# LSTM kernel: half-major gate layout, one more Strassen-Winograd quad, and split banks for the last four steps

A Trainium2 kernel in Tile, reviewed for correctness before it was run.

## The reference

~~~python
import numpy as np
import jax
import jax.numpy as jnp
def _softmax(x, axis=-1):
    return jax.nn.softmax(x, axis=axis)
def _gelu(x):
    return jax.nn.gelu(x, approximate=True)
def _silu(x):
    return jax.nn.silu(x)
def _sigmoid(x):
    return jax.nn.sigmoid(x)
def _layernorm(x, axis=-1, eps=1e-05):
    m = jnp.mean(x, axis=axis, keepdims=True)
    v = jnp.var(x, axis=axis, keepdims=True)
    return (x - m) / jnp.sqrt(v + eps)
def _scatter_add(tgt, idx, src, axis=0):
    return tgt.at[idx].add(src)
def _segment_sum(src, seg, n):
    return jax.ops.segment_sum(src, seg, n)
kernel_name = 'mk_cond_resid_d1_seqx_r2_26c2ff'
def setup_inputs(seed: int=0):
    np.random.seed(seed)
    _w = jnp.asarray
    def _rec_inputs():
        import jax
        import jax.numpy as jnp
        _rk = jax.random.key(seed)
        x = -0.000125 + 0.9999 * jax.random.normal(jax.random.fold_in(_rk, 1), (32, 512, 512), jnp.float32)
        _lenS = 512 - jax.random.randint(jax.random.fold_in(_rk, 7), (32,), 0, max(1, 512 // 4) + 1, jnp.int32)
        _lenS2 = 512 - jax.random.randint(jax.random.fold_in(_rk, 8), (32,), 0, max(1, 512 // 4) + 1, jnp.int32)
        cond_1024 = -0.00493535 + 1.00056 * jax.random.normal(jax.random.fold_in(_rk, 11), (32, 512), jnp.float32)
        return (x, cond_1024)
    x, cond_1024 = _rec_inputs()
    def _L0_cond_setup():
        import jax, jax.numpy as jnp
        import numpy as np
        import math
        N, T, D, H = (64, 256, 512, 512)
        def lstm_forward(x, h0, Wx, Wh, b):
            Hd = h0.shape[1]
            xW = jnp.einsum('ntd,dg->ntg', x, Wx) + b
            c0 = jnp.zeros_like(h0)
            def step(carry, xw_t):
                prev_h, prev_c = carry
                a = xw_t + prev_h @ Wh
                i = jax.nn.sigmoid(a[:, :Hd])
                f = jax.nn.sigmoid(a[:, Hd:2 * Hd])
                o = jax.nn.sigmoid(a[:, 2 * Hd:3 * Hd])
                g = jnp.tanh(a[:, 3 * Hd:])
                next_c = f * prev_c + i * g
                next_h = o * jnp.tanh(next_c)
                return ((next_h, next_c), next_h)
            (_, _), hs = jax.lax.scan(step, (h0, c0), jnp.swapaxes(xW, 0, 1))
            return jnp.swapaxes(hs, 0, 1)
        key = jax.random.key(seed)
        k1, k2, k3, k4 = jax.random.split(key, 4)
        x = jax.random.normal(k1, (N, T, D), dtype=jnp.float32)
        h0 = jax.random.normal(k2, (N, H), dtype=jnp.float32)
        Wx = jax.random.normal(k3, (D, 4 * H), dtype=jnp.float32) / math.sqrt(D)
        Wh = jax.random.normal(k4, (H, 4 * H), dtype=jnp.float32) / math.sqrt(H)
        b = jnp.zeros((4 * H,), dtype=jnp.float32)
        return {'x': x, 'h0': h0, 'Wx': Wx, 'Wh': Wh, 'b': b}
    _L0_cond_all = _L0_cond_setup()
    _L0_cond_in = {k: v for k, v in _L0_cond_all.items() if k in ('Wx', 'Wh', 'b')}
    del _L0_cond_all
    return {'x': x, 'cond_1024': cond_1024, 'L0_cond_Wx': _L0_cond_in['Wx'], 'L0_cond_Wh': _L0_cond_in['Wh'], 'L0_cond_b': _L0_cond_in['b']}
def reference(x, cond_1024, L0_cond_Wx, L0_cond_Wh, L0_cond_b):
    import jax
    import jax.numpy as jnp
    def _L0_cond_ref(x, h0, Wx, Wh, b):
        import jax, jax.numpy as jnp
        import numpy as np
        import math
        N, T, D, H = (64, 256, 512, 512)
        def lstm_forward(x, h0, Wx, Wh, b):
            Hd = h0.shape[1]
            xW = jnp.einsum('ntd,dg->ntg', x, Wx) + b
            c0 = jnp.zeros_like(h0)
            def step(carry, xw_t):
                prev_h, prev_c = carry
                a = xw_t + prev_h @ Wh
                i = jax.nn.sigmoid(a[:, :Hd])
                f = jax.nn.sigmoid(a[:, Hd:2 * Hd])
                o = jax.nn.sigmoid(a[:, 2 * Hd:3 * Hd])
                g = jnp.tanh(a[:, 3 * Hd:])
                next_c = f * prev_c + i * g
                next_h = o * jnp.tanh(next_c)
                return ((next_h, next_c), next_h)
            (_, _), hs = jax.lax.scan(step, (h0, c0), jnp.swapaxes(xW, 0, 1))
            return jnp.swapaxes(hs, 0, 1)
        return lstm_forward(x, h0, Wx, Wh, b)
    x = x + _L0_cond_ref(x, cond_1024, L0_cond_Wx, L0_cond_Wh, L0_cond_b)
    return x
_drawn_inputs = setup_inputs
def setup_inputs(seed=0):
    import zlib
    import numpy as np
    out = dict(_drawn_inputs(seed))
    spreads = {'L0_cond_b': (0.0, 0.1)}
    factors = {}
    for name, (base, spread) in spreads.items():
        noise = np.random.default_rng([zlib.crc32(name.encode()), seed]).standard_normal(out[name].shape)
        drawn = base * np.exp(spread * noise) if base else spread * noise
        out[name] = jnp.asarray(drawn.astype(out[name].dtype))
    for name, factor in factors.items():
        out[name] = (out[name] * factor).astype(out[name].dtype)
    return out
~~~

## The kernel before

This version passed the check below.

~~~python
from contextlib import ExitStack
import concourse.bass as bass
import concourse.tile as tile
from concourse import mybir
from concourse._compat import with_exitstack
F32 = mybir.dt.float32
AF = mybir.ActivationFunctionType
PSUM = bass.MemoryType.PSUM
P = 128
B = 32
T = 512
NJ = 4
G = 4
TC = 8
NCHUNK = T // TC
FIRST = 2
LAST = T // 4 - 2
LEAD = 11
BEGIN = {1: 0, 5: 1, 6: 3, 7: 6, 2: 7, 3: 7, 4: 9}
WINDOWS = T + LEAD
@with_exitstack
def kernel_body(
    ctx: ExitStack,
    tc: tile.TileContext,
    x: bass.AP,
    h0: bass.AP,
    wx: bass.AP,
    wh: bass.AP,
    bias: bass.AP,
    out: bass.AP,
):
    nc = tc.nc
    const = ctx.enter_context(tc.tile_pool(name="const", bufs=1))
    xpool = ctx.enter_context(tc.tile_pool(name="xpool", bufs=3))
    spool = ctx.enter_context(tc.tile_pool(name="spool", bufs=2))
    upool = ctx.enter_context(tc.tile_pool(name="upool", bufs=1))
    opool = ctx.enter_context(tc.tile_pool(name="opool", bufs=2))
    work = ctx.enter_context(tc.tile_pool(name="work", bufs=1))
    psum = ctx.enter_context(tc.tile_pool(name="psum", bufs=1, space=PSUM))
    pa = [psum.tile([P, 4, P], F32, name=f"pa_{i}") for i in range(3)]
    slot = {1: (0, 0), 7: (0, 1), 5: (1, 0), 4: (1, 1), 6: (2, 0), 2: (2, 1), 3: (2, 2)}
    pb = psum.tile([P, 4, P], F32, name="pb")
    pbslot = {1: 0, 7: 0, 5: 0, 4: 1, 6: 0, 2: 1, 3: 2}
    pp = psum.tile([P, 4, P], F32, name="pp")
    ge = psum.tile([P, G, P], F32, name="ge")
    go = [psum.tile([P, G, P], F32, name=f"go_{i}") for i in range(2)]
    last_banks = [pa[1], pa[0], pp, pb, pa[2], go[0], ge, go[1]]
    def gates_of(t):
        if t >= 4 * LAST:
            return last_banks[t - 4 * LAST]
        return ge if t % 2 == 0 else go[(t % 4) // 2]
    xcs, sums = {}, {}
    def load_chunk(c):
        xc = xpool.tile([P, TC, NJ, B], F32, name=f"xc_{c}", tag="xc")
        nc.sync.dma_start(out=xc.rearrange("p t q b -> p (t q b)"), in_=x[c])
        xcs[c] = xc
    def blocks(c):
        return xcs[c].rearrange("p (d r s) (k e) b -> p d r s k e b", d=2, r=2, s=2, k=2, e=2)
    def inner_sums(eng, dst, a11, a12, a21, a22):
        return [
            lambda: eng.tensor_add(dst[:, 0], a21, a22),
            lambda: eng.tensor_sub(dst[:, 1], dst[:, 0], a11),
            lambda: eng.tensor_sub(dst[:, 2], a11, a21),
            lambda: eng.tensor_sub(dst[:, 3], a12, dst[:, 1]),
        ]
    def early_sums(eng, c):
        v = blocks(c)
        s = spool.tile([P, 2, 2, 2, 2, B], F32, name=f"sa_{c}", tag="sa")
        n = spool.tile([P, 4, 4, B], F32, name=f"na_{c}", tag="na")
        n1 = spool.tile([P, 4, 2, B], F32, name=f"n1_{c}", tag="n1")
        sums[c] = {"sa": s, "na": n, "n1": n1}
        f = s.rearrange("p i d s e b -> p i d s (e b)")
        w = v.rearrange("p d r s k e b -> p d r s k (e b)")
        z = s.rearrange("p i d s e b -> p (i d) s e b")
        return [
            *inner_sums(eng, n1, *(v[:, :, 0, i, 0, e] for i in range(2) for e in range(2))),
            lambda: eng.tensor_add(f[:, 0], w[:, :, 1, :, 0], w[:, :, 1, :, 1]),
            lambda: eng.tensor_sub(f[:, 1], f[:, 0], w[:, :, 0, :, 0]),
            *inner_sums(eng, n, *(z[:, :, i, e] for i in range(2) for e in range(2))),
        ]
    def late_sums(eng, c):
        v = blocks(c)
        s = spool.tile([P, 2, 2, 2, 2, B], F32, name=f"sb_{c}", tag="sb")
        n = spool.tile([P, 4, 4, B], F32, name=f"nb_{c}", tag="nb")
        n2 = spool.tile([P, 4, 2, 2, B], F32, name=f"n2_{c}", tag="n2")
        sums[c] |= {"sb": s, "nb": n, "n2": n2}
        f = s.rearrange("p i d s e b -> p i d s (e b)")
        fa = sums[c]["sa"].rearrange("p i d s e b -> p i d s (e b)")
        w = v.rearrange("p d r s k e b -> p d r s k (e b)")
        z = s.rearrange("p i d s e b -> p (i d) s e b")
        return [
            lambda: eng.tensor_sub(f[:, 0], w[:, :, 0, :, 0], w[:, :, 1, :, 0]),
            lambda: eng.tensor_sub(f[:, 1], w[:, :, 0, :, 1], fa[:, 1]),
            *inner_sums(eng, n, *(z[:, :, i, e] for i in range(2) for e in range(2))),
            *inner_sums(eng, n2, *(v[:, :, :, i, 1, e] for i in range(2) for e in range(2))),
        ]
    INNER = {1: (0, 0), 2: (0, 1), 4: (1, 1)}
    SUM = {5: 0, 6: 1, 7: 2, 3: 3}
    def operand(r, s, quad):
        c, d = divmod(quad, 2)
        z = sums[c]
        if r in INNER:
            big, k = INNER[r]
            if s in INNER:
                i, e = INNER[s]
                return blocks(c)[:, d, big, i, k, e]
            return z["n1"][:, SUM[s], d] if r == 1 else z["n2"][:, SUM[s], d, big]
        group = "a" if r in (5, 6) else "b"
        i = {5: 0, 6: 1, 7: 0, 3: 1}[r]
        if s in INNER:
            return z["s" + group][:, i, d, INNER[s][0], INNER[s][1]]
        return z["n" + group][:, SUM[s], 2 * i + d]
    bias_sb = const.tile([P, G, P], F32, name="bias_sb")
    h_init = const.tile([P, NJ, B], F32, name="h_init")
    w_sb = {r: const.tile([P, 8 if r == 1 else 7, NJ, P], F32, name=f"w_{r}") for r in range(1, 8)}
    w12 = const.tile([P, 4, NJ, P], F32, name="w12")
    raw = {(0, 0): w_sb[1], (0, 1): w12, (1, 0): w_sb[2], (1, 1): w_sb[3]}
    wh_sb = const.tile([P, NJ, NJ, G * P], F32, name="wh_sb")
    def load_raw(k, gg):
        nc.sync.dma_start(
            out=raw[k, gg][:, 0:4].rearrange("p s j u -> p (s j u)"),
            in_=wx[2 * k + gg],
        )
    bias_row = w_sb[7][0:1, 0:NJ].rearrange("p s j u -> p s (j u)")
    nc.sync.dma_start(out=bias_row, in_=bias.rearrange("j g u -> j (g u)").unsqueeze(0))
    load_chunk(0)
    load_raw(0, 0)
    load_chunk(1)
    load_raw(0, 1)
    load_raw(1, 0)
    load_raw(1, 1)
    nc.sync.dma_start(out=h_init.rearrange("p q b -> p (q b)"), in_=h0)
    for k in range(NJ):
        nc.sync.dma_start(out=wh_sb[:, k], in_=wh[:, k])
    def outer_weight(r):
        a, b = {5: (w12, w_sb[1]), 7: (w_sb[3], w12), 6: (w_sb[3], w_sb[5]), 4: (w_sb[2], w_sb[6])}[r]
        nc.vector.tensor_sub(w_sb[r][:, 0:4], a[:, 0:4], b[:, 0:4])
    def inner_weight(r, s):
        w = w_sb[r]
        a, b = {5: (1, 0), 6: (3, 4), 7: (3, 1), 4: (2, 5)}[s]
        nc.vector.tensor_sub(w[:, place(r, s)], w[:, a], w[:, b])
    def place(r, s):
        return 7 if (r, s) == (1, 4) else {1: 0, 2: 2, 3: 3, 4: 1}.get(s, s - 1)
    def raw_blocks(k, gg, e, late):
        if late and k == 1 and e == 0:
            return w_sb[5][:, 2 * gg : 2 * gg + 2]
        return raw[k, gg][:, 2 * e : 2 * e + 2]
    def reload():
        for gg in range(2):
            nc.sync.dma_start(
                out=w_sb[5][:, 2 * gg : 2 * gg + 2].rearrange("p s j u -> p (s j u)"),
                in_=wx[2 + gg][:, 0 : 2 * NJ * P],
            )
    c_init = work.tile([P, P], F32, name="c_init", tag="c", bufs=2)
    nc.vector.memset(c_init, 0.0)
    ones = const.tile([1, B], F32, name="ones")
    nc.vector.memset(ones, 1.0)
    xr1 = upool.tile([P, 4, P], F32, name="xr1")
    xr5 = upool.tile([P, 4, P], F32, name="xr5")
    b1 = bias_sb[:, 0:2]
    db = const.tile([P, 2, P], F32, name="db")
    def clear(bank):
        for j in range(NJ):
            nc.tensor.matmul(
                bank[j * B : (j + 1) * B],
                c_init[:, 0:B],
                c_init.unsqueeze(1).to_broadcast([P, 4, P]),
                start=True,
                stop=True,
            )
    def first_bias(bank):
        for j in range(NJ):
            nc.tensor.matmul(bank[j * B : (j + 1) * B], ones, bias_row[:, j], start=True, stop=True)
    U = {}
    def start_sums():
        nc.vector.tensor_sub(db, bias_sb[:, 2:4], b1)
        nc.scalar.copy(xr1[:, 2], b1[:, 0])
        nc.scalar.copy(xr5[:, 2], db[:, 0])
    def read_out(r, quad):
        if r == 1:
            U[6, quad] = upool.tile([P, 4, P], F32, name=f"u1_{quad}", tag="u1")
            U[23, quad] = upool.tile([P, 2, 4, P], F32, name=f"u23_{quad}", tag="u23", bufs=2)
            nc.scalar.copy(U[6, quad], pp)
            nc.scalar.copy(U[23, quad][:, 0], pp)
        else:
            i, tag, bufs = {5: (5, "p5", 2), 6: (7, "u2", 1), 7: (4, "u3", 1)}[r]
            U[i if r != 5 else "p5", quad] = u = upool.tile([P, 4, P], F32, name=f"{tag}_{quad}", tag=tag, bufs=bufs)
            nc.scalar.copy(u, pp)
    def sum_of(r, quad):
        return {1: xr1, 5: xr5}.get(r) or U[r, quad]
    def slot_of(r, quad):
        return (2, 3) if r == 4 and quad >= LAST - 2 else slot[r]
    def acc(r, quad):
        i, n = slot_of(r, quad)
        return pa[i][:, n]
    def both(t):
        return t.rearrange("p (s n) u -> p s n u", n=2)[:, :, 1]
    def first_add(r, quad):
        u = sum_of(r, quad)
        src = {1: b1, 5: db}.get(r)
        nc.vector.tensor_add(u[:, 0], acc(r, quad), u[:, 0] if src is None else src[:, 0])
        nc.vector.tensor_add(
            both(u),
            pb[:, pbslot[r]].unsqueeze(1).to_broadcast([P, 2, P]),
            both(u) if src is None else src[:, 1].unsqueeze(1).to_broadcast([P, 2, P]),
        )
    def second_add(r, quad):
        u = sum_of(r, quad)
        nc.vector.tensor_add(u[:, 1], acc(r, quad), u[:, 1])
    def seed(r, quad):
        u = sum_of(r, quad)
        top, bottom = (pp[:, 0:2], pp[:, 2:4]) if r != 4 else (ge[:, 0:2], go[1][:, 0:2])
        nc.scalar.copy(top, u[:, 0:2])
        nc.vector.tensor_add(bottom, acc(r, quad).unsqueeze(1).to_broadcast([P, 2, P]), u[:, 2:4])
    def first_add23(quad):
        u = U[23, quad]
        a = pa[2][:, 1:3]
        nc.vector.tensor_add(u[:, :, 0], a, u[:, :, 0])
        for i in range(2):
            nc.vector.tensor_add(both(u[:, i]), pb[:, 1 + i].unsqueeze(1).to_broadcast([P, 2, P]), both(u[:, i]))
    def second_add23(quad):
        u = U[23, quad]
        nc.vector.tensor_add(u[:, :, 1], pa[2][:, 1:3], u[:, :, 1])
    def seed23(quad):
        u = U[23, quad]
        nc.scalar.copy(ge.rearrange("p (i n) u -> p i n u", i=2), u[:, :, 0:2])
        nc.vector.tensor_add(
            go[0].rearrange("p (i n) u -> p i n u", i=2),
            pa[2][:, 1:3].unsqueeze(2).to_broadcast([P, 2, 2, P]),
            u[:, :, 2:4],
        )
    def inner(r, s, quad, dst, start=False):
        for j in range(NJ):
            nc.tensor.matmul(
                dst[j * B : (j + 1) * B],
                operand(r, s, quad),
                w_sb[r][:, place(r, s), j],
                start=start,
                stop=True,
                skip_group_check=True,
            )
    def private(r, quad, ss=(2, 3, 4)):
        if r in (2, 3):
            g = 2 * (r - 2)
            dst = {2: ge[:, g], 3: ge[:, g + 1], 4: go[0][:, g]}
        elif r == 4:
            dst = {2: ge[:, 0], 3: ge[:, 1], 4: go[1][:, 0]}
        else:
            dst = {2: pp[:, 0], 3: pp[:, 1], 4: pp[:, 2]}
        for s in ss:
            inner(r, s, quad, dst[s])
    def direct(t, pairs, bank=None):
        c, tt = divmod(t, TC)
        bank = gates_of(t) if bank is None else bank
        fresh = not written(bank)
        for k, gg in pairs:
            for e in range(2):
                for j in range(NJ):
                    nc.tensor.matmul(
                        bank[j * B : (j + 1) * B, 2 * gg : 2 * gg + 2],
                        xcs[c][:, tt, 2 * k + e],
                        raw_blocks(k, gg, e, t >= 4 * LAST)[:, :, j],
                        start=fresh and (k, gg, e) == (0, 0, 0),
                        stop=True,
                        skip_group_check=True,
                    )
    def written(bank):
        return bank in (ge, *go, pp)
    parked = {}
    def set_bias(t):
        nc.scalar.copy(gates_of(t), parked.pop(t, bias_sb))
    def add_bias(t):
        nc.vector.tensor_add(gates_of(t), gates_of(t), bias_sb)
    def park(t, bank, tag):
        parked[t] = upool.tile([P, 4, P], F32, name=f"parked_{t}", tag=tag)
        nc.scalar.copy(parked[t], bank)
    def quad_at(r, k, stage):
        quad, rest = divmod(k - BEGIN[r] - stage, 4)
        return quad if rest == 0 and FIRST <= quad < LAST else None
    def evacuate(k):
        for r in (1, 5, 6, 7):
            q = quad_at(r, k, 4)
            if q is not None:
                read_out(r, q)
        for q, rest in (divmod(k - 7, 4),):
            if rest == 0 and FIRST <= q < LAST:
                nc.vector.tensor_add(U[23, q][:, 1], U[7, q], U["p5", q])
        for q, rest in (divmod(k - 10, 4),):
            if rest == 0 and FIRST <= q < LAST:
                nc.vector.tensor_add(U["p5", q], U[4, q], U["p5", q])
        for q, rest in (divmod(k - 12, 4),):
            if rest == 0 and FIRST <= q < LAST:
                p5 = U["p5", q]
                nc.scalar.copy(ge[:, 2:4], p5[:, 0:2])
                nc.scalar.copy(go[1][:, 2:4], p5[:, 2:4])
        q = quad_at(2, k, 1)
        if q is not None:
            first_add23(q)
        for r in (5, 1, 4, 6, 7):
            q = quad_at(r, k, 1)
            if q is not None:
                first_add(r, q)
        q = quad_at(2, k, 2)
        if q is not None:
            second_add23(q)
        for r in (6, 7, 5, 4, 1):
            q = quad_at(r, k, 2)
            if q is not None:
                second_add(r, q)
        q = quad_at(2, k, 3)
        if q is not None:
            seed23(q)
        for r in (4, 6, 7, 5, 1):
            q = quad_at(r, k, 3)
            if q is not None:
                seed(r, q)
    def input_part(k):
        for stage, s in ((2, 7), (1, 6)):
            for r in (7, 6, 2, 3, 1, 5, 4):
                q = quad_at(r, k, stage)
                if q is not None:
                    inner(r, s, q, acc(r, q))
        first = set()
        for s in (1, 5):
            for r in (1, 5, 4, 7, 6, 2, 3):
                q = quad_at(r, k, 0)
                if q is not None:
                    bank = slot_of(r, q)[0] if s == 1 else "b"
                    inner(r, s, q, acc(r, q) if s == 1 else pb[:, pbslot[r]], bank not in first)
                    first.add(bank)
        for r in (7, 6, 1, 5, 3, 2, 4):
            q = quad_at(r, k, 3)
            if q is not None:
                private(r, q, (2, 3) if r == 2 else (2, 3, 4))
        q = quad_at(2, k, 4)
        if q is not None:
            private(2, q, (4,))
    state = {"c": c_init, "ht": h_init}
    def h_part(t):
        g = gates_of(t)
        for k in range(NJ):
            for j in range(NJ):
                nc.tensor.matmul(
                    g[j * B : (j + 1) * B],
                    state["ht"][:, k, :],
                    wh_sb[:, k, j, :],
                    start=False,
                    stop=True,
                    skip_group_check=True,
                )
    def cell(t):
        n, tt = divmod(t, TC)
        g = gates_of(t)
        s = work.tile([P, G, P], F32, name=f"s_{t}", tag="s")
        nc.scalar.activation(s[:, 0:2, :], g[:, 0:2, :], AF.Sigmoid)
        nc.scalar.activation(s[:, 3, :], g[:, 3, :], AF.Tanh)
        nc.scalar.activation(s[:, 2, :], g[:, 2, :], AF.Sigmoid)
        fc = work.tile([P, P], F32, name=f"fc_{t}", tag="fc")
        ig = work.tile([P, P], F32, name=f"ig_{t}", tag="ig")
        c = work.tile([P, P], F32, name=f"c_{t}", tag="c", bufs=2)
        tc_t, h = ig, fc
        ht = work.tile([P, NJ, B], F32, name=f"ht_{t}", tag="ht", bufs=3)
        halves = [slice(0, P // 2), slice(P // 2, P)]
        nc.vector.tensor_mul(fc, s[:, 1, :], state["c"])
        for u in halves:
            nc.vector.tensor_mul(ig[:, u], s[:, 0, u], s[:, 3, u])
        for u in halves:
            nc.vector.tensor_add(c[:, u], fc[:, u], ig[:, u])
        for u in halves:
            nc.scalar.activation(tc_t[:, u], c[:, u], AF.Tanh)
        for u in halves:
            nc.vector.tensor_mul(h[:, u], s[:, 2, u], tc_t[:, u])
        for i, u in enumerate(halves):
            nc.vector.transpose(ht[:, 2 * i : 2 * i + 2].rearrange("p q b -> p (q b)"), h[:, u])
        state["c"], state["ht"] = c, ht
        if t == T - 1:
            last = opool.tile([P, 2, NJ, B], F32, name="last", tag="oc")
            for i in range(2):
                q = slice(2 * i, 2 * i + 2)
                nc.vector.tensor_add(last[:, 0, q], xcs[n][:, tt, q], ht[:, q])
            nc.sync.dma_start(out=out[n][:, tt * P :], in_=last[:, 0].rearrange("p q b -> p (q b)"))
            return
        if tt % 2 == 0:
            state["oc"] = opool.tile([P, 2, NJ, B], F32, name=f"oc_{t}", tag="oc")
        nc.gpsimd.tensor_add(state["oc"][:, tt % 2], xcs[n][:, tt], ht)
        if tt % 2 == 1 or t == T - 2:
            m = tt % 2 + 1
            nc.sync.dma_start(
                out=out[n][:, (tt + 1 - m) * P : (tt + 1) * P],
                in_=state["oc"][:, 0:m].rearrange("p t q b -> p (t q b)"),
            )
    weights = {
        0: [(5, 6)],
        1: [(1, 4), (5, 7), 6, (6, 5)],
        2: [(5, 4), (6, 6)],
        3: [(6, 7)],
        4: [4, (6, 4)],
        5: [7, (7, 5)],
        6: [(7, 6), (2, 5), (3, 5), (2, 6), (3, 6)],
        7: [(7, 7), (2, 7), (3, 7), (4, 5)],
        8: [(7, 4), (4, 6)],
        9: [(3, 4)],
        10: [(2, 4), (4, 7)],
        11: [(4, 4)],
    }
    def make(what):
        outer_weight(what) if isinstance(what, int) else inner_weight(*what)
    def make_weights(k):
        for what in weights.get(k - 4 * FIRST, ()):
            make(what)
    ALL = ((0, 0), (0, 1), (1, 0), (1, 1))
    bias_at = {12: (2,), 13: (5,), 14: (4,), 15: (7,), 16: (6,)}
    direct_at = {k: [(t, ALL) for t in bias_at[k] if t not in (2, 4)] for k in bias_at}
    direct_at[11], direct_at[12] = [(3, ALL[2:3])], [(3, ALL[3:4])]
    def first_direct(k):
        pairs = {8: ALL[0:2], 9: ALL[2:3], 10: ALL[3:4]}.get(k, ())
        for pair in pairs:
            direct(2, (pair,), gates_of(3))
            if k == 10:
                park(2, gates_of(3), "u3")
                set_bias(3)
            for t in (0, 1):
                direct(t, (pair,))
        if k == 10:
            direct(3, ALL[0:2])
    end = 4 * LAST
    free_at = (504, 509, 510, 510, 512, 513, 514, 515)
    todo = [(end + i, (pair,)) for i in range(8) for pair in ALL]
    bias_after = {}
    for k in range(504, WINDOWS):
        bias_at[k] = tuple(end + i for i in range(8) if free_at[i] == k and written(gates_of(end + i)))
        count = sum(
            n
            for r in BEGIN
            for stage, n in enumerate((2, 1, 1, 2 if r == 2 else 3, 1 if r == 2 else 0))
            if quad_at(r, k, stage) is not None
        )
        room = (12 - count) // 4 if k < 513 else 2 + k % 2
        direct_at[k] = []
        while todo and free_at[todo[0][0] - end] <= k and room > 0:
            t = todo[0][0]
            direct_at[k].append(todo.pop(0))
            room -= 1
            if not written(gates_of(t)):
                bias_after[t] = k + 1
        assert not todo or todo[0][0] > k - LEAD + 1
    assert not todo
    with tc.manual_schedule():
        warm = work.tile([P, G, P], F32, name="warm", tag="s")
        nc.scalar.activation(warm[:, 0], c_init, AF.Sigmoid)
        nc.vector.memset(xr1, 0.0)
        for bank in (go[1], ge):
            clear(bank)
        first_bias(pp)
        clear(go[0])
        nc.vector.tensor_copy(go[1], pp)
        nc.scalar.copy(bias_sb, pp)
        for t in (0, 1):
            set_bias(t)
        make((1, 5))
        make((1, 6))
        start_sums()
        first = early_sums(nc.vector, 1)
        for op in first[:6]:
            op()
        make((1, 7))
        make(5)
        for op in first[6:]:
            op()
        make((5, 5))
        early, late = {}, {}
        for k in range(4 * FIRST, WINDOWS):
            t = k - LEAD
            c, rest = divmod(k + 5, TC)
            if rest == 0 and 2 <= c < NCHUNK:
                load_chunk(c)
            if k == 4 * LAST + 1:
                reload()
            if t >= 0:
                h_part(t)
            evacuate(k)
            for i in bias_at.get(k, ()):
                set_bias(i)
            for i in bias_after:
                if bias_after[i] == k:
                    add_bias(i)
            for first, sums_of, made, cut in ((-1, early_sums, early, 5), (3, late_sums, late, 3)):
                c, rest = divmod(k - first, TC)
                if (2 if sums_of is early_sums else 1) <= c < NCHUNK - 1 and rest in (0, 2):
                    if rest == 0:
                        made[c] = sums_of(nc.vector, c)
                    for op in made[c][:cut] if rest == 0 else made.pop(c)[cut:]:
                        op()
            make_weights(k)
            if t < 0:
                first_direct(k)
            input_part(k)
            if k == 10:
                direct(4, ALL, pp)
                park(4, pp, "u2")
            if t >= 0:
                for what in direct_at.get(k, ()):
                    direct(*what)
                cell(t)
_INS = ["x", "cond_1024", "L0_cond_Wx", "L0_cond_Wh", "L0_cond_b"]
def _laid_out(name, a):
    import numpy as _np
    if name == "x":
        a = a.reshape(B, NCHUNK, TC, NJ, NJ, B).transpose(1, 3, 5, 2, 4, 0).reshape(NCHUNK, P, TC * P)
    elif name == "cond_1024":
        a = a.reshape(B, NJ, NJ, B).transpose(1, 3, 2, 0).reshape(P, P)
    elif name == "L0_cond_Wx":
        a = a.reshape(NJ, 2, 2, B, 2, 2, NJ, P).transpose(1, 4, 0, 3, 2, 5, 6, 7).reshape(4, P, 4 * NJ * P)
    elif name == "L0_cond_Wh":
        a = a.reshape(NJ, NJ, B, G, NJ, P).transpose(0, 2, 1, 4, 3, 5).reshape(P, NJ, NJ, G * P)
    else:
        a = a.reshape(G, NJ, P).transpose(1, 0, 2)
    return _np.ascontiguousarray(a)
def kernel(**inputs):
    import numpy as _np
    import concourse.bacc as _bacc
    import concourse.tile as _tile
    from concourse import mybir as _mybir
    from concourse.bass_utils import run_bass_kernel_spmd as _run
    nc = _bacc.Bacc("TRN2", target_bir_lowering=False, num_devices=1)
    arrays, args = {}, []
    for name in _INS:
        a = _laid_out(name, _np.asarray(inputs[name]))
        arrays[f"in_{name}_dram"] = a
        args.append(nc.dram_tensor(f"in_{name}_dram", a.shape, _mybir.dt.from_np(a.dtype), kind="ExternalInput").ap())
    args.append(nc.dram_tensor("out_0_dram", (NCHUNK, P, TC * P), F32, kind="ExternalOutput").ap())
    with _tile.TileContext(nc) as tc:
        kernel_body(tc, *args)
    r = _run(nc, [arrays], core_ids=[0])
    got = r.results[0]["out_0_dram"]
    got = got.reshape(NCHUNK, NJ, B, TC, NJ, B).transpose(5, 0, 3, 1, 4, 2).reshape(B, T, NJ * P)
    return _np.ascontiguousarray(got)
~~~

## The change

The change shortens both ends of the recurrence. The gate columns are re-laid out as (half, gate, unit), so the last four time steps can keep each 64-unit half in its own PSUM bank and finish one half while the matmuls of the other still run. The fast input product now covers one more quad of steps, and the start-up splits the first input load, moves the bias load to the scalar queue and rebalances the direct products. The last step is written to DRAM untransposed, added to a pre-transposed copy of x, and put in order on the host.

~~~diff
--- before.py
+++ after.py
@@ -13,12 +13,13 @@
 G = 4
 TC = 8
 NCHUNK = T // TC
 FIRST = 2
-LAST = T // 4 - 2
+LAST = T // 4 - 1
 LEAD = 11
 BEGIN = {1: 0, 5: 1, 6: 3, 7: 6, 2: 7, 3: 7, 4: 9}
 WINDOWS = T + LEAD
+H = P // 2
 @with_exitstack
 def kernel_body(
     ctx: ExitStack,
     tc: tile.TileContext,
@@ -43,12 +44,12 @@
     pbslot = {1: 0, 7: 0, 5: 0, 4: 1, 6: 0, 2: 1, 3: 2}
     pp = psum.tile([P, 4, P], F32, name="pp")
     ge = psum.tile([P, G, P], F32, name="ge")
     go = [psum.tile([P, G, P], F32, name=f"go_{i}") for i in range(2)]
-    last_banks = [pa[1], pa[0], pp, pb, pa[2], go[0], ge, go[1]]
+    last_banks = [(pa[1], pa[0]), (pp, pb), (pa[2], go[0]), (ge, go[1])]
+    def half_of(t, h):
+        return last_banks[t - 4 * LAST][h][:, 0:2]
     def gates_of(t):
-        if t >= 4 * LAST:
-            return last_banks[t - 4 * LAST]
         return ge if t % 2 == 0 else go[(t % 4) // 2]
     xcs, sums = {}, {}
     def load_chunk(c):
         xc = xpool.tile([P, TC, NJ, B], F32, name=f"xc_{c}", tag="xc")
@@ -120,16 +121,24 @@
         nc.sync.dma_start(
             out=raw[k, gg][:, 0:4].rearrange("p s j u -> p (s j u)"),
             in_=wx[2 * k + gg],
         )
+    def load_steps(i):
+        if 0 not in xcs:
+            xcs[0] = xpool.tile([P, TC, NJ, B], F32, name="xc_0", tag="xc")
+        nc.sync.dma_start(
+            out=xcs[0][:, 4 * i : 4 * i + 4].rearrange("p t q b -> p (t q b)"),
+            in_=x[0][:, 4 * i * P : 4 * (i + 1) * P],
+        )
     bias_row = w_sb[7][0:1, 0:NJ].rearrange("p s j u -> p s (j u)")
-    nc.sync.dma_start(out=bias_row, in_=bias.rearrange("j g u -> j (g u)").unsqueeze(0))
-    load_chunk(0)
+    nc.scalar.dma_start(out=bias_row, in_=bias.rearrange("j g u -> j (g u)").unsqueeze(0))
+    load_steps(0)
     load_raw(0, 0)
     load_chunk(1)
     load_raw(0, 1)
     load_raw(1, 0)
     load_raw(1, 1)
+    load_steps(1)
     nc.sync.dma_start(out=h_init.rearrange("p q b -> p (q b)"), in_=h0)
     for k in range(NJ):
         nc.sync.dma_start(out=wh_sb[:, k], in_=wh[:, k])
     def outer_weight(r):
@@ -158,18 +167,18 @@
     xr1 = upool.tile([P, 4, P], F32, name="xr1")
     xr5 = upool.tile([P, 4, P], F32, name="xr5")
     b1 = bias_sb[:, 0:2]
     db = const.tile([P, 2, P], F32, name="db")
-    def clear(bank):
+    def warm_up(bank):
         for j in range(NJ):
             nc.tensor.matmul(
                 bank[j * B : (j + 1) * B],
                 c_init[:, 0:B],
                 c_init.unsqueeze(1).to_broadcast([P, 4, P]),
                 start=True,
                 stop=True,
             )
-    def first_bias(bank):
+    def spread_bias(bank):
         for j in range(NJ):
             nc.tensor.matmul(bank[j * B : (j + 1) * B], ones, bias_row[:, j], start=True, stop=True)
     U = {}
     def start_sums():
@@ -248,20 +257,25 @@
         else:
             dst = {2: pp[:, 0], 3: pp[:, 1], 4: pp[:, 2]}
         for s in ss:
             inner(r, s, quad, dst[s])
-    def direct(t, pairs, bank=None):
+    def direct(t, pairs, bank=None, fresh=False):
         c, tt = divmod(t, TC)
-        bank = gates_of(t) if bank is None else bank
-        fresh = not written(bank)
+        last = t >= 4 * LAST
+        if not last:
+            bank = gates_of(t) if bank is None else bank
         for k, gg in pairs:
+            if last:
+                fresh = not written(last_banks[t - 4 * LAST][gg]) and k == 0
             for e in range(2):
                 for j in range(NJ):
                     nc.tensor.matmul(
-                        bank[j * B : (j + 1) * B, 2 * gg : 2 * gg + 2],
+                        half_of(t, gg)[j * B : (j + 1) * B]
+                        if last
+                        else bank[j * B : (j + 1) * B, 2 * gg : 2 * gg + 2],
                         xcs[c][:, tt, 2 * k + e],
-                        raw_blocks(k, gg, e, t >= 4 * LAST)[:, :, j],
-                        start=fresh and (k, gg, e) == (0, 0, 0),
+                        raw_blocks(k, gg, e, last)[:, :, j],
+                        start=fresh and e == 0 and (last or gg == 0),
                         stop=True,
                         skip_group_check=True,
                     )
     def written(bank):
@@ -335,52 +349,66 @@
         q = quad_at(2, k, 4)
         if q is not None:
             private(2, q, (4,))
     state = {"c": c_init, "ht": h_init}
+    HALVES = [slice(0, H), slice(H, P)]
     def h_part(t):
-        g = gates_of(t)
-        for k in range(NJ):
+        if t < 4 * LAST:
+            order = [(gates_of(t).rearrange("p n u -> p (n u)"), slice(0, G * P), k) for k in range(NJ)]
+        else:
+            halves = [(half_of(t, i).rearrange("p n u -> p (n u)"), slice(i * G * H, (i + 1) * G * H)) for i in range(2)]
+            if t < T - 1:
+                order = [(*z, k) for kk in (0, 2) for z in halves for k in (kk, kk + 1)]
+            else:
+                order = [(*z, k) for z in halves for k in range(NJ)]
+        for g, u, k in order:
             for j in range(NJ):
                 nc.tensor.matmul(
                     g[j * B : (j + 1) * B],
                     state["ht"][:, k, :],
-                    wh_sb[:, k, j, :],
+                    wh_sb[:, k, j, u],
                     start=False,
                     stop=True,
                     skip_group_check=True,
                 )
+    def x_last():
+        state["x"] = work.tile([P, P], F32, name="x_last")
+        nc.vector.transpose(state["x"], xcs[NCHUNK - 1][:, TC - 1].rearrange("p q b -> p (q b)"))
     def cell(t):
         n, tt = divmod(t, TC)
-        g = gates_of(t)
-        s = work.tile([P, G, P], F32, name=f"s_{t}", tag="s")
-        nc.scalar.activation(s[:, 0:2, :], g[:, 0:2, :], AF.Sigmoid)
-        nc.scalar.activation(s[:, 3, :], g[:, 3, :], AF.Tanh)
-        nc.scalar.activation(s[:, 2, :], g[:, 2, :], AF.Sigmoid)
+        by_gate = lambda a: a.rearrange("p n u -> p (n u)").rearrange("p (h g u) -> p h g u", g=G, u=H)
+        s = work.tile([P, 2, G, H], F32, name=f"s_{t}", tag="s")
         fc = work.tile([P, P], F32, name=f"fc_{t}", tag="fc")
         ig = work.tile([P, P], F32, name=f"ig_{t}", tag="ig")
         c = work.tile([P, P], F32, name=f"c_{t}", tag="c", bufs=2)
         tc_t, h = ig, fc
         ht = work.tile([P, NJ, B], F32, name=f"ht_{t}", tag="ht", bufs=3)
-        halves = [slice(0, P // 2), slice(P // 2, P)]
-        nc.vector.tensor_mul(fc, s[:, 1, :], state["c"])
-        for u in halves:
-            nc.vector.tensor_mul(ig[:, u], s[:, 0, u], s[:, 3, u])
-        for u in halves:
-            nc.vector.tensor_add(c[:, u], fc[:, u], ig[:, u])
-        for u in halves:
-            nc.scalar.activation(tc_t[:, u], c[:, u], AF.Tanh)
-        for u in halves:
-            nc.vector.tensor_mul(h[:, u], s[:, 2, u], tc_t[:, u])
-        for i, u in enumerate(halves):
-            nc.vector.transpose(ht[:, 2 * i : 2 * i + 2].rearrange("p q b -> p (q b)"), h[:, u])
+        for part in ([(0, 1)] if t < 4 * LAST else [(0,), (1,)]):
+            g = by_gate(gates_of(t) if t < 4 * LAST else half_of(t, part[0]))
+            n2 = slice(part[0], part[-1] + 1)
+            units = slice(H * part[0], H * (part[-1] + 1))
+            both = lambda a: a.rearrange("p (h u) -> p h u", u=H)[:, n2]
+            nc.scalar.activation(s[:, n2, 0:2], g[:, :, 0:2], AF.Sigmoid)
+            nc.scalar.activation(s[:, n2, 3], g[:, :, 3], AF.Tanh)
+            nc.scalar.activation(s[:, n2, 2], g[:, :, 2], AF.Sigmoid)
+            nc.vector.tensor_mul(both(fc), s[:, n2, 1], both(state["c"]))
+            for i in part:
+                nc.vector.tensor_mul(ig[:, HALVES[i]], s[:, i, 0], s[:, i, 3])
+            for i in part:
+                nc.vector.tensor_add(c[:, HALVES[i]], fc[:, HALVES[i]], ig[:, HALVES[i]])
+            for i in part:
+                nc.scalar.activation(tc_t[:, HALVES[i]], c[:, HALVES[i]], AF.Tanh)
+            for i in part:
+                nc.vector.tensor_mul(h[:, HALVES[i]], s[:, i, 2], tc_t[:, HALVES[i]])
+            if t == T - 1:
+                nc.vector.tensor_add(tc_t[:, units], h[:, units], state["x"][:, units])
+                nc.sync.dma_start(out=out[n][:, tt * P + units.start : tt * P + units.stop], in_=tc_t[:, units])
+                continue
+            for i in part:
+                nc.vector.transpose(ht[:, 2 * i : 2 * i + 2].rearrange("p q b -> p (q b)"), h[:, HALVES[i]])
+        if t == T - 1:
+            return
         state["c"], state["ht"] = c, ht
-        if t == T - 1:
-            last = opool.tile([P, 2, NJ, B], F32, name="last", tag="oc")
-            for i in range(2):
-                q = slice(2 * i, 2 * i + 2)
-                nc.vector.tensor_add(last[:, 0, q], xcs[n][:, tt, q], ht[:, q])
-            nc.sync.dma_start(out=out[n][:, tt * P :], in_=last[:, 0].rearrange("p q b -> p (q b)"))
-            return
         if tt % 2 == 0:
             state["oc"] = opool.tile([P, 2, NJ, B], F32, name=f"oc_{t}", tag="oc")
         nc.gpsimd.tensor_add(state["oc"][:, tt % 2], xcs[n][:, tt], ht)
         if tt % 2 == 1 or t == T - 2:
@@ -390,10 +418,10 @@
                 in_=state["oc"][:, 0:m].rearrange("p t q b -> p (t q b)"),
             )
     weights = {
         0: [(5, 6)],
-        1: [(1, 4), (5, 7), 6, (6, 5)],
-        2: [(5, 4), (6, 6)],
+        1: [(1, 4), (5, 7)],
+        2: [6, (6, 5), (5, 4), (6, 6)],
         3: [(6, 7)],
         4: [4, (6, 4)],
         5: [7, (7, 5)],
         6: [(7, 6), (2, 5), (3, 5), (2, 6), (3, 6)],
@@ -409,65 +437,74 @@
         for what in weights.get(k - 4 * FIRST, ()):
             make(what)
     ALL = ((0, 0), (0, 1), (1, 0), (1, 1))
     bias_at = {12: (2,), 13: (5,), 14: (4,), 15: (7,), 16: (6,)}
-    direct_at = {k: [(t, ALL) for t in bias_at[k] if t not in (2, 4)] for k in bias_at}
-    direct_at[11], direct_at[12] = [(3, ALL[2:3])], [(3, ALL[3:4])]
+    direct_at = {
+        11: [(3, ALL[2:3])],
+        12: [(3, ALL[3:4])],
+        13: [(5, ALL[0:2])],
+        14: [(5, ALL[2:4])],
+        15: [(7, ALL)],
+        16: [(6, ALL)],
+    }
     def first_direct(k):
-        pairs = {8: ALL[0:2], 9: ALL[2:3], 10: ALL[3:4]}.get(k, ())
-        for pair in pairs:
-            direct(2, (pair,), gates_of(3))
-            if k == 10:
-                park(2, gates_of(3), "u3")
-                set_bias(3)
-            for t in (0, 1):
-                direct(t, (pair,))
-        if k == 10:
-            direct(3, ALL[0:2])
+        banks = {1: go[0], 0: ge, 2: go[1], 3: pp}
+        if k == 8:
+            for pair in ALL[0:2]:
+                for t in banks:
+                    direct(t, (pair,), banks[t], t == 1)
+        elif k == 9:
+            for t in (2, 0, 1):
+                direct(t, ALL[2:3], banks[t])
+        elif k == 10:
+            for t in (2, 0, 1):
+                direct(t, ALL[3:4], banks[t])
+            park(2, go[1], "u3")
+            nc.scalar.copy(go[1], pp)
+            nc.scalar.copy(pp, bias_sb)
+            add_bias(1)
     end = 4 * LAST
-    free_at = (504, 509, 510, 510, 512, 513, 514, 515)
-    todo = [(end + i, (pair,)) for i in range(8) for pair in ALL]
-    bias_after = {}
-    for k in range(504, WINDOWS):
-        bias_at[k] = tuple(end + i for i in range(8) if free_at[i] == k and written(gates_of(end + i)))
-        count = sum(
-            n
-            for r in BEGIN
-            for stage, n in enumerate((2, 1, 1, 2 if r == 2 else 3, 1 if r == 2 else 0))
-            if quad_at(r, k, stage) is not None
-        )
-        room = (12 - count) // 4 if k < 513 else 2 + k % 2
-        direct_at[k] = []
-        while todo and free_at[todo[0][0] - end] <= k and room > 0:
-            t = todo[0][0]
-            direct_at[k].append(todo.pop(0))
-            room -= 1
-            if not written(gates_of(t)):
-                bias_after[t] = k + 1
-        assert not todo or todo[0][0] > k - LEAD + 1
-    assert not todo
+    free_at = ((508, 513), (514, 514), (516, 517), (518, 519))
+    last_at = {
+        509: [(0, 0, 0)],
+        511: [(0, 0, 1)],
+        513: [(0, 1, 0)],
+        514: [(0, 1, 1)],
+        515: [(1, 0, 0), (1, 0, 1)],
+        516: [(1, 1, 0), (1, 1, 1)],
+        517: [(2, 0, 0), (2, 0, 1)],
+        518: [(2, 1, 0), (2, 1, 1)],
+        519: [(3, 0, 0), (3, 0, 1)],
+        520: [(3, 1, 0)],
+        521: [(3, 1, 1)],
+    }
+    bias_before, bias_after = {}, {}
+    for k, products in last_at.items():
+        direct_at[k] = [(end + i, ((kk, h),)) for i, h, kk in products]
+        for i, h, kk in products:
+            assert free_at[i][h] <= k
+            if kk == 0:
+                if written(last_banks[i][h]):
+                    bias_before.setdefault(k, []).append((end + i, h))
+                else:
+                    bias_after.setdefault(k + 1, []).append((end + i, h))
     with tc.manual_schedule():
         warm = work.tile([P, G, P], F32, name="warm", tag="s")
         nc.scalar.activation(warm[:, 0], c_init, AF.Sigmoid)
         nc.vector.memset(xr1, 0.0)
-        for bank in (go[1], ge):
-            clear(bank)
-        first_bias(pp)
-        clear(go[0])
-        nc.vector.tensor_copy(go[1], pp)
-        nc.scalar.copy(bias_sb, pp)
-        for t in (0, 1):
-            set_bias(t)
+        for bank in (go[1], pp, go[0]):
+            warm_up(bank)
+        spread_bias(ge)
+        nc.scalar.copy(bias_sb, ge)
+        nc.scalar.copy(go[1], bias_sb)
+        nc.scalar.copy(pp, bias_sb)
         make((1, 5))
         make((1, 6))
+        make((1, 7))
+        for op in early_sums(nc.vector, 1):
+            op()
         start_sums()
-        first = early_sums(nc.vector, 1)
-        for op in first[:6]:
-            op()
-        make((1, 7))
         make(5)
-        for op in first[6:]:
-            op()
         make((5, 5))
         early, late = {}, {}
         for k in range(4 * FIRST, WINDOWS):
             t = k - LEAD
@@ -475,26 +512,28 @@
             if rest == 0 and 2 <= c < NCHUNK:
                 load_chunk(c)
             if k == 4 * LAST + 1:
                 reload()
+                x_last()
             if t >= 0:
                 h_part(t)
             evacuate(k)
             for i in bias_at.get(k, ()):
                 set_bias(i)
-            for i in bias_after:
-                if bias_after[i] == k:
-                    add_bias(i)
+            for i, h in bias_before.get(k, ()):
+                nc.scalar.copy(half_of(i, h), bias_sb[:, 2 * h : 2 * h + 2])
+            for i, h in bias_after.get(k, ()):
+                nc.vector.tensor_add(half_of(i, h), half_of(i, h), bias_sb[:, 2 * h : 2 * h + 2])
             for first, sums_of, made, cut in ((-1, early_sums, early, 5), (3, late_sums, late, 3)):
                 c, rest = divmod(k - first, TC)
-                if (2 if sums_of is early_sums else 1) <= c < NCHUNK - 1 and rest in (0, 2):
+                if (2 if sums_of is early_sums else 1) <= c < NCHUNK and rest in (0, 2):
                     if rest == 0:
                         made[c] = sums_of(nc.vector, c)
                     for op in made[c][:cut] if rest == 0 else made.pop(c)[cut:]:
                         op()
-            make_weights(k)
             if t < 0:
                 first_direct(k)
+            make_weights(k)
             input_part(k)
             if k == 10:
                 direct(4, ALL, pp)
                 park(4, pp, "u2")
@@ -509,13 +548,14 @@
         a = a.reshape(B, NCHUNK, TC, NJ, NJ, B).transpose(1, 3, 5, 2, 4, 0).reshape(NCHUNK, P, TC * P)
     elif name == "cond_1024":
         a = a.reshape(B, NJ, NJ, B).transpose(1, 3, 2, 0).reshape(P, P)
     elif name == "L0_cond_Wx":
-        a = a.reshape(NJ, 2, 2, B, 2, 2, NJ, P).transpose(1, 4, 0, 3, 2, 5, 6, 7).reshape(4, P, 4 * NJ * P)
+        a = a.reshape(NJ, 2, 2, B, 2, 2, NJ, 2, H)
+        a = a.transpose(1, 7, 0, 3, 2, 4, 6, 5, 8).reshape(4, P, 4 * NJ * P)
     elif name == "L0_cond_Wh":
-        a = a.reshape(NJ, NJ, B, G, NJ, P).transpose(0, 2, 1, 4, 3, 5).reshape(P, NJ, NJ, G * P)
+        a = a.reshape(NJ, NJ, B, G, NJ, 2, H).transpose(0, 2, 1, 4, 5, 3, 6).reshape(P, NJ, NJ, G * P)
     else:
-        a = a.reshape(G, NJ, P).transpose(1, 0, 2)
+        a = a.reshape(G, NJ, 2, H).transpose(1, 2, 0, 3).reshape(NJ, G, P)
     return _np.ascontiguousarray(a)
 def kernel(**inputs):
     import numpy as _np
     import concourse.bacc as _bacc
@@ -533,5 +573,8 @@
         kernel_body(tc, *args)
     r = _run(nc, [arrays], core_ids=[0])
     got = r.results[0]["out_0_dram"]
     got = got.reshape(NCHUNK, NJ, B, TC, NJ, B).transpose(5, 0, 3, 1, 4, 2).reshape(B, T, NJ * P)
-    return _np.ascontiguousarray(got)
+    got = _np.ascontiguousarray(got)
+    last = r.results[0]["out_0_dram"][-1, :, (TC - 1) * P :]
+    got[:, -1] = last.reshape(NJ, B, NJ * B).transpose(1, 0, 2).reshape(B, NJ * P)
+    return got
~~~

## The check

The check is the build for the chip, then a run in the instruction-level simulator with its race detector on. The run must end, and the outputs must be finite and agree with the reference within bounds. The ways it can end:

A. it passes
B. a data race: two accesses to the same memory (SBUF, PSUM or DRAM) that nothing orders, a PSUM bank conflict among them
C. a semaphore race: a wait that different increments can meet, or an increment or clear that is not ordered with a wait and can change what the wait sees
D. deadlock or hang: instructions wait on each other for ever, whether the build finds the cycle, the simulator stops, or the run times out
E. NaN or inf turns up in an output or on the way
F. wrong values: finite, but they differ from the reference by more than the check allows
G. a read of memory that was never written or still holds another tile's data, or an access out of bounds
H. the build refuses the kernel: no space, an operand or instruction that the hardware rules do not allow, or a check of the builder such as low-precision accumulation
I. the chip stops the program with an error

## The review, before the run

**Layouts.**
- Wx is transposed to (k, h, j_in, 32, e, g//2, j, g%2, u). Block `2*gg + inner` therefore holds columns `h*256 + g*64 + u`.
- Wh ends in (j, h, g, u) and the bias in (j, h, g, u), which is the same order.
- `by_gate` splits 512 columns into (2, 4, 64), or 256 into (1, 4, 64). Gates 0 to 3 stay i, f, o, g, and unit `h*64 + u` matches `HALVES`. Safe.

**Start-up PSUM bits.**
- `warm_up` sets the written-bits of `go[1]`, `pp` and `go[0]`; `spread_bias(ge)` sets those of `ge`.
- Step 1 in `go[0]` starts at pair (0,0), e=0. Pair (0,1) finds its bits clear and overwrites, and `add_bias(1)` adds the bias at k=10.
- Steps 0, 2 and 3 accumulate onto a bias already in `ge`, `go[1]` and `pp`. Step 2 is parked before `nc.scalar.copy(go[1], pp)` overwrites its bank.
- Step 4 uses `pp` after the bias is copied back, and is parked before r=1 seeds `pp` at k=11.

**Weights.**
- Outer 6 moved to k=10 and still precedes (5,4), which destroys slot 1 of `w_sb[5]`. r=6 first reads at k=11.
- (3,4) and (2,4) at k=17 and 18 follow the last early direct at k=16.
- `reload()` at k=509 follows the last r=5 read, which is quad 126's private products at k=508. The first use is at k=511.

**Tail banks (last quad 126), last old access against first new write.**
- `pa[1]`: the seeds of (5,126) and (4,124) at 508; direct at 509. r=4 of quads 125 and 126 goes to `pa[2][:, 3]` through `slot_of`.
- `pa[0]`: seed(7,126) in `evacuate(513)`; direct later in the same window.
- `pp`: read_out(7) at 514; bias copy at 515.
- `pb`: first_add(4) at 514; direct at 516.
- `pa[2]`: seed(4) at 516; direct at 517.
- `go[0]`, `ge`, `go[1]`: cells of 505, 506 and 507 at 516, 517 and 518; bias copies at 518, 519 and 520.
- Steps 508 to 511 run at 519 to 522, and their last products fall at 514, 516, 518 and 521.

**Start flags in the tail.** r=4's start at 509 and 513 clears all of `pa[2]`'s bits. `input_part` issues stage 2 (s=7) before any stage 0, so groups 6, 2 and 3 are already complete. At 511 r=4's s=7 likewise precedes r=2's start. In the unwritten banks, `start` fires once per quadrant. `bias_after` adds on the vector engine leave the bits set, so later products accumulate, as the Trainium skill's PSUM page states.

**Sums and slots.** Chunk 63 is loaded at 499. Its early sums run at 503 and 505 and its late sums at 507 and 509. Quad 126 starts at 504 with r=1, which needs only `n1`, written at 503. Chunk 61's last `n2` reader is at 504. Chunk 60's x slot is freed by window 498.

**Last cell.** `fc`/`h` and `ig`/`tc_t` are aliased by half, and the halves are disjoint. `x_last` block-transposes x to (j,b) by (q,u), matching `h`. Step 510 flushes its single `oc` row. The host transpose (j,b,unit) to (b,j,unit) is right, and `got` is already a fresh copy.

**Engine order.** Every wait points backwards in program order, so there is no cycle. The two halves use different banks, and no vector operation takes two PSUM inputs.

**Least trust: SBUF space.** Per partition: const 147072, xpool 12288, spool 22528, upool 22528, opool 2048 and work 6144 (including the new 512-byte `x_last`) total 212608 bytes. The SBUF page of the Trainium skill gives 224 − 16, about 208 KiB, or about 212800. It fits with about 200 bytes left. Smaller doubts are `ht_511`, which is allocated but never written, and one DMA now issued from the scalar queue.

Chances: A 88%, B 2%, C 1%, D 1%, E 1%, F 3%, G 1%, H 3%, I 0%.

Forecast: A.

## The result

The version passed the check. It also gave the right result on a Trainium2 chip.

## Why

The outcome is a pass. The evidence is one passing check and one right result on the chip. No run with a part left out is shown, so each "would have" below is reasoned from the code and not run.

**Start flags at the head.** Step 1 is built in `go[0]` with `start=fresh and e == 0 and (last or gg == 0)`. At k=8 both pairs (0,0) and (0,1) come in with `fresh` true, yet only (0,0), e=0 carries the flag, once per 32-partition quadrant. Together these four flags clear the written-bits of the whole bank. Pair (0,1) then overwrites columns 2:4, and the pairs at k=9 and k=10 accumulate. Without the `gg == 0` term, (0,1) would clear the bits of columns 0:2, and (1,0) would overwrite the first partial sum. The bias comes last, through `add_bias(1)`. Steps 0, 2 and 3 accumulate on a bias whose bits were set by `spread_bias(ge)` and `warm_up`.

**Start flags in the tail.** `pa[2]` holds groups 6, 2, 3 and, for quads 125 and 126, group 4 by way of `slot_of`. Group 4's starts fall at k=509 and k=513, and group 2's start for quad 126 at k=511. `input_part` runs `for stage, s in ((2, 7), (1, 6))` before the stage 0 products. Each older group has therefore had its last product into the bank when the bits are cleared, and only its data is read afterwards. With the stage 0 products first, the s=7 products would have overwritten their sums.

**Reuse of the banks.** The last old access comes before the first new one in every case:
- `pa[1]`: 508, then 509.
- `pa[0]`: `evacuate(513)`, then the product later in the same window.
- `pp`: 514, then 515.
- `pb`: 514, then 516.
- `pa[2]`: 516, then 517.
- `go[0]`, `ge`, `go[1]`: cells in windows 516, 517 and 518, then bias copies at 518, 519 and 520.

The line `assert free_at[i][h] <= k` checks the products against a hand-written table, so it is only as good as that table. The window counts agree with it.

**One more quad.** `LAST = T // 4 - 1` makes quad 126 a fast quad, which needs the sums of chunk 63. The bound changed with it, to `c < NCHUNK`. With the old `NCHUNK - 1`, `sums[63]` would not exist when quad 126 begins at k=504.

**Weights.** In `2: [6, (6, 5), (5, 4), (6, 6)]` the outer difference 6 reads `w_sb[5][:, 0:4]` before (5,4) replaces slot 1. The reverse order would have spoiled `w_sb[6]`. Group 6 first reads its weights at k=11, one window later. `reload()` at k=509 follows the last read of `w_sb[5]` by group 5, at k=508.

**Layouts.** Wx, Wh and the bias were all moved to (half, gate, unit), and `by_gate` reads them that way. Leaving one of the three in the old order would have mixed gates. The last step leaves the chip as partition (j, b), column unit, and `got[:, -1] = ...transpose(1, 0, 2)...` puts it in order. `x_last` transposes x in 32×32 blocks to the same layout as `h`.

**Space.** The tiles sum to 212608 bytes per partition against about 212800. The build accepted this.

The evidence does not show how near the outputs came to the bound, nor whether the change made the kernel faster.

## On a chip

The Trainium skill's PSUM page says that written-bits persist from one kernel to the next and that a wrong start flag gives wrong numbers without an error, so a simulator pass rests on the simulator following those bits as the chip does. Here the run on the Trainium2 chip also gave the right result, with `warm_up` and `spread_bias` setting the gate banks' bits first. Speed remains open: no timing is shown.

## The review in hindsight

The forecast was right. The deciding step was the window count for each tail bank, "last old access against first new write", together with "`input_part` issues stage 2 (s=7) before any stage 0", which closed the place in the tail where group 4's slot in `pa[2]` puts a start flag next to groups 6, 2 and 3.

The SBUF sum named as least trusted agrees with the tile sizes in the code, and the build accepted the kernel.

One real gap remains. "Every wait points backwards in program order, so there is no cycle" is asserted, and the hand-over of the hidden state between split steps was not traced. In `h_part`, the order `for kk in (0, 2) for z in halves for k in (kk, kk + 1)` reads `ht[:, 0:2]`, which the first half's transposes write, before `ht[:, 2:4]`. These lines agree with the claim, but the review did not go through them. The split load of chunk 0 by `load_steps` was also passed over.

## What to carry to other kernels

When accumulation groups share a PSUM bank, list every matmul that carries a start flag and check that no other group already begun in that bank and quadrant still has an accumulating product to come. When a bank gets a new owner, count the window of the last old access and of the first new write, even where an assert compares against a hand-written table. When a loop bound such as `LAST` moves, follow it into the producers' bounds, and when a weight layout moves, check every operand that meets in the same columns.
